# A change to a kernel

A Trainium2 kernel in raw Bass. Each change is traced through the code before it is run; then its result is given, and at the end why.

## The inputs

The reference program's inputs, by name, type and shape:

~~~text
L0_attn_x: float32 [4, 2048, 256]
L0_attn_Wq_down: float32 [256, 1024]
L0_attn_Wk_down: float32 [256, 1024]
L0_attn_Wv_down: float32 [256, 1024]
L0_attn_Wq_up_c: float32 [64, 8]
L0_attn_Wq_up_e: float32 [64, 8]
L0_attn_Wk_up_c: float32 [64, 8]
L0_attn_Wk_up_e: float32 [64, 8]
L0_attn_Wv_up: float32 [64, 16]
L0_attn_Wc: float32 [256, 256]
L0_ffn_Wr: float32 [256, 8]
L0_ffn_br: float32 [8]
L0_ffn_W1: float32 [8, 256, 512]
L0_ffn_b1: float32 [8, 512]
L0_ffn_W2: float32 [8, 512, 256]
L0_ffn_b2: float32 [8, 256]
~~~

## The kernel

This version passes the check below. Parts that the changes do not touch are left out, as marked.

~~~python
from contextlib import ExitStack
import math
import concourse.bass as bass
from concourse import mybir
P = 128
B, T, C = 4, 2048, 256
H, L, DH = 16, 64, 16
DHE = DH // 2
E, F = 8, 512
EPS = 1e-5
TB = 512
TILES = TB // P
CH = T // TB
NB = B * CH
QT = T // P
CC = C // P
HP = H // 2
GH = 4
HG = H // GH
NG = B * HG
VW = DH + 1
PARTS = 2
PRIMED = 1
ALU = mybir.AluOpType
ACT = mybir.ActivationFunctionType
AX = mybir.AxisListType
# ... lines 27 to 32 left out
    def __init__(self, engine, sem, base=0):
        self.engine, self.sem, self.base, self.n = engine, sem, base, 0
# ... lines 35 to 40 left out
        last = nc.vector.bn_stats(stats[:, j, :], x[:, j, :])
# ... lines 42 to 44 left out
        last = nc.vector.bn_aggr(mv[:, j, :], stats[:, j, :])
# ... lines 46 to 51 left out
    for _ in range(3):
# ... lines 53 to 66 left out
    nc.gpsimd.affine_select(out=ident[:, :], in_=ident[:, :], compare_op=ALU.not_equal, fill=1.0, base=0,
                            pattern=[[-1, P]], channel_multiplier=1).then_inc(sem, 1)
# ... lines 69 to 73 left out
    last = NB // 2 - 1
    body(NB - 2, 0, last, lambda: first(NB - 1, 1, last))
    body(NB - 1, 1, last, lambda: None)
def project(nc, x, downs, ups, rope_cos, rope_sin, parts_dram, v_dram):
    NDOWN = 3
    with ExitStack() as ctx:
        def sb(name, shape, dt):
            return ctx.enter_context(nc.sbuf_tensor(name, shape, dt))
        def sem(name):
            return ctx.enter_context(nc.semaphore(name))
        def bank(name):
            return ctx.enter_context(nc.psum_tensor(name, [P, 512], F32))
        ident = sb("ident1", [P, P], F32)
# ... lines 87 to 124 left out
        dve_alone = sem("dve_alone1")
        pool_alone = sem("pool_alone1")
# ... lines 127 to 212 left out
        def _(act):
# ... lines 214 to 223 left out
            def turn_rows(n, u, k):
                for a in range(CC):
                    act.wait_ge(xt_turned, CC * n + a + 1 + PRIMED)
                    nc.scalar.copy(xt_hi[:, u, a, :], ps_t[a][:, :]).then_inc(xt_hi_made, 1)
            def body(n, u, k, start_next):
                act.wait_ge(parts_out[u], k * (4 * 16) + 16 * PRIMED)
                act.wait_ge(v_stored[u], k * 16 + 16 * PRIMED)
                for i in range(2):
                    act.wait_ge(projected, 4 * n + i + 1)
                    nc.scalar.copy(parts[:, u, i, 0, :], ps_p[i][:, :]).then_inc(part1_made, 1)
                act.wait_ge(raw_read, 2 * n + PRIMED)
                for i in range(2):
                    act.wait_ge(projected, 4 * n + i + 3)
                    nc.scalar.copy(raw[:, i, :], ps_p[2 + i][:, :]).then_inc(raw_copied, 1)
                for j in range(2):
                    act.wait_ge(v_projected, 2 * n + j + 1)
                    for s in range(2):
                        last = nc.scalar.copy(
                            v_out[:, u, :, 2 * j + s, :, 0:DH],
                            ps_v[j][:, s * C:(s + 1) * C].rearrange("p (a h d) -> p a h d", a=HG, h=GH))
                    last.then_inc(v_copied, 1)
                start_next()
                for i in range(2):
                    act.wait_ge(turned_made, 2 * n + i + 1)
                    nc.scalar.copy(parts[:, u, 2 + i, 0, :], turned[:, i, :]).then_inc(part1_made, 1)
            pipeline(act, turn_rows, body)
        @block.vector
        def _(dve):
            for s in (raw_read, plain_made, xt_lo_made):
                dve.sem_inc(s, PRIMED)
            def fold_low():
                for m in range(NDOWN):
                    dve.wait_ge(w_hi_made, m + 1)
                    nc.vector.tensor_tensor(out=w_lo[:, m, :, :].rearrange("p a n -> p (a n)"), in0=ps_p[m][:, :],
                                            in1=w_hi[:, m, :, :].bitcast(F32).rearrange("p a n -> p (a n)"),
                                            op=ALU.subtract).then_inc(w_made, 1)
# ... lines 260 to 271 left out
            def body(n, u, k, start_next):
                for a in range(CC):
                    dve.wait_ge(xt_hi_made, CC * n + a + 1)
                    nc.vector.tensor_tensor(out=xt_lo[:, u, a, :], in0=ps_t[a][:, :],
                                            in1=xt_hi[:, u, a, :].bitcast(F32),
                                            op=ALU.subtract).then_inc(xt_lo_made, 1)
                start_next()
                dve.wait_ge(turned_split, 2 * n + PRIMED)
                dve.sem_inc(dve_alone, 1)
                for i in range(2):
                    dve.wait_ge(raw_copied, 2 * n + i + 1 + PRIMED)
                    dve.sem_inc(dve_alone, 1)
                    nc.vector.stream_shuffle(swapped[:, i, :], raw[:, i, :],
                                             [j ^ H for j in range(32)]).then_inc(swap_made, 1)
                    nc.vector.tensor_tensor(out=turned[:, i, :], in0=raw[:, i, :],
                                            in1=cos[:, bass.ds(n % CH * TB, TB)],
                                            op=ALU.mult).then_inc(raw_read, 1)
                for i in range(2):
                    dve.wait_ge(part1_made, 4 * n + i + 1)
                    nc.vector.tensor_tensor(out=parts[:, u, i, 1, :], in0=ps_p[i][:, :],
                                            in1=parts[:, u, i, 0, :].bitcast(F32),
                                            op=ALU.subtract).then_inc(plain_made, 1)
                for i in range(2):
                    dve.wait_ge(raw_read, 2 * n + i + 1 + PRIMED)
                    dve.wait_ge(sine_made, 2 * n + i + 1)
                    nc.vector.tensor_tensor(out=turned[:, i, :], in0=turned[:, i, :],
                                            in1=swapped[:, i, :], op=ALU.add).then_inc(turned_made, 1)
            pipeline(dve, normalise, body)
        @block.tensor
        def _(pe):
# ... lines 302 to 316 left out
            for m in range(NDOWN):
                for a in range(CC):
                    for pair in range(HP):
                        to = ps_p[m][:, a * C:(a + 1) * C]
                        if m < 2:
                            to = to.rearrange("p (f j h) -> p f j h", f=2, j=DHE)[:, :, :, 2 * pair:2 * pair + 2]
                        else:
                            to = to[:, pair * 2 * DH:(pair + 1) * 2 * DH]
                        last = nc.tensor.matmul(to, down_t[:, m, pair, a * P:(a + 1) * P],
# ... lines 326 to 328 left out
                                                skip_group_check=True)
                last.then_inc(folded, 1)
            pe.wait_ge(w_made, NDOWN)
            with pe.Fori(0, NB // 2) as k:
                for u in range(2):
# ... lines 334 to 336 left out
                    for a in range(CC):
                        for j in range(TILES):
                            last = nc.tensor.transpose(ps_t[a][:, j * P:(j + 1) * P],
                                                       xn[:, u, j, a * P:(a + 1) * P], ident[:, :])
                        last.then_inc(xt_turned, 1)
                    pe.wait_ge(xt_lo_made, CC * n + CC + PRIMED)
                    for i, (m, half) in enumerate(PROJ):
                        pe.wait_ge(plain_made if i < 2 else raw_copied, 2 * n + PRIMED)
                        for a in range(CC):
                            cols = slice(half * P, (half + 1) * P)
# ... lines 347 to 352 left out
                        for a in range(CC):
                            cols = slice(j * P, (j + 1) * P)
                            last = three_products(nc, ps_v[j // 2][:, (j % 2) * C:(j % 2 + 1) * C],
                                                  (xt_hi[:, u, a, cols], xt_lo[:, u, a, cols]),
                                                  (w_hi[:, 2, a, :], w_lo[:, 2, a, :]),
                                                  a == 0 and j % 2 == 0, a == CC - 1)
                        if j % 2:
                            last.then_inc(v_projected, 1)
STACK = 3 * DH
ROWS = STACK + PARTS
HALF_ROWS = 64
EARLY = 12
# ... lines 365 to 375 stand in the diff
    while at < len(pieces):
        n = 2 if len(groups) % 2 == 0 else 1
        groups.append(pieces[at:at + n])
        at += n
# ... lines 380 to 404 stand in the diff
        tile_free[tile], issued = start + max(width / clock, 110), start
# ... lines 406 to 427 stand in the diff
            return "columns" if kind == "sum" else "rows"
        def start_of(kind):
# ... lines 430 to 436 stand in the diff
        mode = m
        if kind == "max":
            e = maxes[at]
            at += 1
            plan.append(e)
# ... lines 442 to 453 stand in the diff
            plan.append(("scores", k))
            end = max(columns(h % 2, TB - STEP_LOW[step], ready[kind]) for step, h in groups[k])
            widths = [TB - STEP_LOW[step] for step, _ in groups[k]]
            for w in widths if len(set(widths)) > 1 else [sum(widths)]:
# ... lines 458 to 498 stand in the diff
        def sem(name):
            return ctx.enter_context(nc.semaphore(name))
        q_st = sb("q_st", [P, 2, 2, T], F32R)
        k_st = sb("k_st", [P, 2, 2, T], F32R)
        v_sb = sb("v_sb", [P, 2, QT, GH, VW], F32)
        prob = sb("prob", [P, PROBS * GH, TB], F32)
        out_sb = sb("out_sb", [P, CH, TB], F32)
        y_sb = sb("y_sb", [P, 2, TILES, GH, DH], F32)
        rec = sb("rec", [P, 2, TILES, GH], F32)
        ident = sb("ident2", [P, P], F32)
        causal = sb("causal", [P, TB], F32)
        junk = sb("junk", [P, SLOTS, 2, TB], F32)
        maxes = sb("maxes", [P, GH, QT, CH], F32)
        minus = sb("minus", [P, GH * EARLY], F32)
        minus_rows = sb("minus_rows", [GH * EARLY, PARTS, P], F32R)
        ps_s = [ctx.enter_context(nc.psum_tensor(f"ps_s{i}", [P, 2 - i, 512], F32)) for i in range(2)]
        ps_m = [ctx.enter_context(nc.psum_tensor(f"ps_m{i}", [P, 2, 512], F32)) for i in range(SLOTS)]
        ps_o = ctx.enter_context(nc.psum_tensor("ps_o", [P, 512], F32))
        ident_made = sem("ident_made2")
        causal_made = sem("causal_made")
# ... lines 519 to 525 stand in the diff
        summed = sem("summed")
# ... lines 527 to 535 stand in the diff
        high_made = sem("high_made")
        rows_out = sem("rows_out")
# ... lines 538 to 602 stand in the diff
            nc.gpsimd.memset(maxes[:, :, :, :], NEG).then_inc(maxes_clear, 1)
            nc.gpsimd.memset(causal[:, :], 0.0).then_inc(causal_made, 1)
            pool.wait_ge(causal_made, 1)
            nc.gpsimd.affine_select(out=causal[:, TB - P:TB], in_=causal[:, TB - P:TB], compare_op=ALU.is_ge,
                                    fill=NEG, base=0, pattern=[[-1, P]],
# ... lines 608 to 666 stand in the diff
                                                   ALU.max)
                w = piece_width(qt, kc)
                for i in range(2):
                    last = nc.vector.tensor_tensor_reduce(junk[:, slot, i, 0:w], bank[:, i, 0:w],
# ... lines 671 to 812 stand in the diff
SLOT_TILES = TOP * B * T // P + E
CLEAR = 8
def mix(nc, x, y_dram, wc, wr, br, w1, w2, w_sb, logits, xn_dram, x1_dram, xs_dram):
    w_hi, w_lo = w_sb
    with ExitStack() as ctx:
        def sb(name, shape, dt):
            return ctx.enter_context(nc.sbuf_tensor(name, shape, dt))
        def sem(name):
            return ctx.enter_context(nc.semaphore(name))
        def bank(name):
            return ctx.enter_context(nc.psum_tensor(name, [P, 512], F32))
        ident = sb("ident3", [P, P], F32)
# ... lines 825 to 830 left out
        yt = sb("yt", [P, 1, CC, TB], F32)
# ... lines 832 to 855 left out
        dve_alone = sem("dve_alone3")
        sp_alone = sem("sp_alone3")
        pool_alone = sem("pool_alone3")
        pe_alone = sem("pe_alone3")
# ... lines 860 to 894 left out
            def load(n, u):
                sp.dma_start(y_in[:, u, :, :], y_v[n, :, :, :]).then_inc(y_loaded[u], 16)
                sp.dma_start(x_in[:, u, :, :], x_v[n, :, :, :]).then_inc(y_loaded[u], 16)
# ... lines 898 to 940 left out
        def _(pool):
# ... lines 942 to 944 left out
            with pool.Fori(0, NB // 2) as k:
                def split(i):
                    chunk = W_PER_LOOP * k + (i % W_PER_LOOP) + (i // W_PER_LOOP) * (NB // 2 * W_PER_LOOP)
                    pool.wait_ge(raw_in, 16 * 2 * W_PER_LOOP * (k + 1))
                    pool.sem_inc(pool_alone, 1)
# ... lines 950 to 1049 left out
def dispatch(nc, logits, tile_numbers, slots, shares, expert_of, xn_dram, xs_dram):
    NT = NB * TILES
    with ExitStack() as ctx:
        def sb(name, shape, dt=F32):
            return ctx.enter_context(nc.sbuf_tensor(name, shape, dt))
        def sem(name):
            return ctx.enter_context(nc.semaphore(name))
# ... lines 1057 to 1069 left out
        tiles = sb("tiles", [P, E])
        ends = [sb(f"ends{i}", [P, E]) for i in range(2)]
        base = sb("base", [P, E])
        slot = sb("slot", [P, NT])
# ... lines 1074 to 1082 left out
        step = sem("gate_step")
# ... lines 1084 to 1090 left out
        pool_alone = sem("pool_alone4")
        sp_alone = sem("sp_alone4")
        dve_alone = sem("dve_alone4")
# ... lines 1094 to 1221 left out
        def sem(name):
            return ctx.enter_context(nc.semaphore(name))
# ... lines 1224 to 1227 left out
        ident = sb("ident5", [P, P])
        rows = sb("rows", [P, 2, C])
# ... lines 1230 to 1238 left out
        rows_in = [sem(f"rows_in{u}") for u in range(2)]
# ... lines 1240 to 1249 left out
        y_stored = [sem(f"ys_stored{u}") for u in range(2)]
        pe_alone = sem("pe_alone5")
        sp_alone = sem("sp_alone5")
        dve_alone = sem("dve_alone5")
# ... lines 1254 to 1270 left out
            def load(s, u):
                sp.dma_start(rows[:, u, :], xs_v[s, :, :]).then_inc(rows_in[u], 16)
# ... lines 1273 to 1421 left out
        def sem(name):
            return ctx.enter_context(nc.semaphore(name))
# ... lines 1424 to 1428 left out
        copied = sem("slots_copied6")
# ... lines 1430 to 1434 left out
        sp_alone, pool_alone, dve_alone = sem("sp_alone6"), sem("pool_alone6"), sem("dve_alone6")
# ... lines 1436 to 1441 left out
            def load(n, u):
                sp.dma_start(acc[:, u, :, :], x1_v[n, :, :, :]).then_inc(x1_in[u], 16)
# ... lines 1444 to 1482 left out
            def body(n, u, k, start_next):
                start_next()
                dve.wait_ge(x1_in[u], 16 * (k + 1))
                dve.sem_inc(dve_alone, 1)
                dve.wait_ge(shares_copied, n + 1)
                dve.sem_inc(dve_alone, 1)
                dve.wait_ge(gathered[u], GATHERS * (k + 1))
                dve.sem_inc(dve_alone, 1)
                for i in range(TOP):
                    for j in range(TILES):
                        last = nc.vector.scalar_tensor_tensor(
                            out=acc[:, u, j, :], in0=found[:, u, i, j, :], scalar=block_shares[:, u, i, j:j + 1],
                            in1=acc[:, u, j, :], op0=ALU.mult, op1=ALU.add)
                    if i == 0:
                        last.then_inc(half_made, 1)
                        dve.wait_ge(half_made, n + 1)
                        dve.sem_inc(dve_alone, 1)
                last.then_inc(acc_made, 1)
# ... lines 1501 to 1503 left out
    v_dram = nc.dram_tensor("v_dram", (HG, P, B * T // P, GH, VW), F32).ap()
    minus_dram = [nc.dram_tensor(f"minus_dram{late}", (PARTS, GH, n, P), F32).ap()
                  for late, n in enumerate((EARLY, QT - EARLY))]
    y_dram = nc.dram_tensor("y_dram", (B * T, C), F32).ap()
# ... lines 1508 to 1546 left out
~~~

## The check

Each version is built for the chip and then run in the instruction-level simulator with its race detector on. The run must end, and the outputs must be finite and agree with the reference within bounds. A version can fail by a data race, a semaphore race, a deadlock, NaN or inf, wrong values, a read of memory that it has not written, or a refusal by the build. The simulator fills memory that was never written with NaN and refuses most reads of bytes that still belong to an earlier tile.

## Change 1, to the kernel above

~~~diff
--- before.py
+++ after.py
@@ -365,11 +365,12 @@
 NEG = -3.0e38
 SLOTS = 2
 PROBS = 6
-AHEAD = 6
 DEEP = 4
+AHEAD = 2
 HOLD = {"max": -180, "scores": -300, "sum": 0, "turn_out": 0}
-STEP_LIST = [(c, kt) for c in range(CH) for kt in range((c + 1) * TILES)]
-STEP_LOW = [max(0, kt - c * TILES) * P for c, kt in STEP_LIST]
+STEP_LIST = [(w, c, kt) for w in range(NG) for c in range(CH) for kt in range((c + 1) * TILES)]
+STEP_LOW = [max(0, kt - c * TILES) * P for _, c, kt in STEP_LIST]
+NSTEP = len(STEP_LIST) // NG
 def score_groups():
     pieces = [(s, h) for s in range(len(STEP_LIST)) for h in range(GH)]
     groups, at = [], 0
@@ -380,25 +381,24 @@
     return groups
 def piece_width(qt, kc):
     return TB if kc < qt // TILES else (qt % TILES + 1) * P
-def attention_plan(groups):
-    def pieces(tiles):
-        return [("max", qt, pair, kc) for qt in tiles for pair in range(2) for kc in range(qt // TILES + 1)]
-    late = [e + (False,) for e in pieces(range(EARLY, QT))]
-    early = [e + (True,) for e in pieces(range(EARLY))]
-    late_ahead = [e[:4] + (True,) for e in late[:AHEAD]]
-    maxes = late[AHEAD:] + [("chain", True)] + early[:2] + [("turn_max", True)] + early[2:] + [
-        ("chain", False)] + late_ahead[:2] + [("turn_max", False)] + late_ahead[2:]
-    ring = 2
-    covers = [max(k for k, g in enumerate(groups) if any(s == step for step, _ in g))
-              for s in range(len(STEP_LIST))]
-    clock = 2.25
+def max_list():
+    turns = [(w, late) for w in range(NG) for late in (False, True)]
+    out = []
+    for i, (w, late) in enumerate(turns):
+        tiles = range(EARLY, QT) if late else range(EARLY)
+        pieces = [("max", w, qt, pair, kc) for qt in tiles for pair in range(2) for kc in range(qt // TILES + 1)]
+        turn = [("turn_max",) + turns[i - 1]] if i else []
+        out += pieces[:AHEAD] + turn + pieces[AHEAD:] + [("chain", w, late)]
+    return out + [("turn_max",) + turns[-1]]
+def attention_plan(groups, covers):
+    maxes = max_list()
+    clock = 2.4
     plan, mode, issued, tile_free = [], "rows", 0.0, [0.0, 0.0]
     vector = scalar = pool = 0.0
-    taken, exp_end = [0.0] * SLOTS, [0.0] * ring
-    outs, exp_done, masked = [], [], {}
+    taken, exp_end = [0.0] * SLOTS, [0.0] * 2
+    outs, exp_done, masked, rows = [], [], {}, {}
     k = s = at = 0
-    copied = rows_ready = 0.0
-    late_ready = math.inf
+    copied = chain_end = 0.0
     def columns(tile, width, ready):
         nonlocal issued
         start = max(tile_free[tile], ready + 127, issued)
@@ -406,22 +406,24 @@
         return tile_free[tile] + 159
     while k < len(groups) or s < len(STEP_LIST) or at < len(maxes) or outs:
         if at < len(maxes) and maxes[at][0] == "chain":
-            vector = rows_ready = max(taken[-1] + 30, vector - 85) + 354
+            vector = chain_end = max(taken[-1] + 30, vector - 85) + 354
             plan.append(maxes[at])
             at += 1
             continue
         ready = {}
         if at < len(maxes):
-            ready["max"] = max(taken[-SLOTS], rows_ready if maxes[at][0] == "turn_max" else 0.0) + 53
+            ready["max"] = max(taken[-SLOTS], chain_end if maxes[at][0] == "turn_max" else 0.0) + 53
         if k < len(groups):
             newest = groups[k][-1][0]
-            if newest < s + DEEP and (STEP_LIST[newest][0] < CH - 1 or late_ready < math.inf):
-                ready["scores"] = max(exp_end[-ring] + 53, late_ready if STEP_LIST[newest][0] == CH - 1 else 0.0)
-        if s < len(STEP_LIST) and k > covers[s]:
-            ready["sum"] = max(exp_done[covers[s]] + 53, masked.get(s, 0.0) + 60,
-                               copied + 53 if STEP_LIST[s][1] == 0 else 0.0)
+            w, c, _ = STEP_LIST[newest]
+            placed = rows.get((w, c == CH - 1))
+            if newest < s + DEEP and placed is not None:
+                ready["scores"] = max(exp_end[-2] + 53, placed)
+        if s < len(STEP_LIST) and k > covers[s][-1]:
+            ready["sum"] = max(exp_done[covers[s][-1]] + 53, masked.get(s, 0.0) + 60,
+                               copied + 53 if STEP_LIST[s][2] == 0 else 0.0)
         if outs:
-            ready["turn_out"] = max(copied, taken[-SLOTS]) + 53
+            ready["turn_out"] = max(outs[0][1], taken[-SLOTS]) + 53
         def mode_of(kind):
             if kind == "turn_out" or kind == "max" and maxes[at][0] == "turn_max":
                 return "whole"
@@ -430,7 +432,8 @@
             m = mode_of(kind)
             drained = issued if m == mode == "rows" else max(tile_free)
             return max(drained + (100 if m != mode else 0), ready[kind] + (127 if m == "rows" else 60))
-        kind = min(ready, key=lambda key: start_of(key) + HOLD[key])
+        hold = dict(HOLD, turn_out=-2000 if len(outs) > 1 else HOLD["turn_out"])
+        kind = min(ready, key=lambda key: start_of(key) + hold[key])
         start, m = start_of(kind), mode_of(kind)
         if m != "rows" or mode != "rows":
             tile_free[:], issued = [start, start], start
@@ -442,12 +445,11 @@
             if e[0] == "turn_max":
                 tile_free[:] = [start + 60, start + 60]
                 vector = max(start + 260, vector - 85) + 543
-                if e[1]:
-                    late_ready = vector + 6500
+                rows[e[1:]] = vector + 6500
             else:
-                w = piece_width(e[1], e[3])
+                w = piece_width(e[2], e[4])
                 end = max(columns(0, w, ready[kind]), columns(1, w, ready[kind]))
-                vector = max(end + 42, vector - 85) + (2 * w * 1.049 + 148 if e[3] < e[1] // TILES else
+                vector = max(end + 42, vector - 85) + (2 * w * 1.049 + 148 if e[4] < e[2] // TILES else
                                                        2 * (w * 1.045 + 152) - 83)
             taken.append(vector)
         elif kind == "scores":
@@ -458,41 +460,36 @@
                 scalar = max(end + 42, scalar - 108) + 0.834 * w + 170
             exp_end.append(scalar)
             exp_done.append(scalar)
-            for step, (c, kt) in enumerate(STEP_LIST):
-                if covers[step] == k and kt >= c * TILES:
-                    pool = masked[step] = max(scalar + 60, pool) + 816
+            for step, h in groups[k]:
+                if STEP_LIST[step][2] >= STEP_LIST[step][1] * TILES and h % 2:
+                    pool = masked[step] = max(scalar + 60, pool) + 408
             k += 1
         elif kind == "sum":
             plan.append(("sum", s))
             end = start + 4 * (TB - STEP_LOW[s]) / clock + 28
             tile_free[:], issued = [end, end], end
             if STEP_LOW[s] == (TILES - 1) * P:
-                outs.append(STEP_LIST[s][0])
                 scalar = copied = max(end + 217, scalar - 108) + 592
+                outs.append((s // NSTEP * CH + STEP_LIST[s][1], copied))
             s += 1
         else:
-            plan.append(("turn_out", outs.pop(0)))
+            plan.append(("turn_out", outs.pop(0)[0]))
             tile_free[:], issued = [start + 430, start + 430], start + 430
             vector = max(start + 630, vector - 85) + 700
             taken.append(vector)
-    return plan, early, late_ahead
+    return plan
 def attend(nc, parts_dram, v_dram, minus_dram, y_dram):
     GROUPS = score_groups()
-    PLAN, EARLY_PIECES, LATE_AHEAD = attention_plan(GROUPS)
-    NSTEP = len(STEP_LIST)
-    NGROUP = len(GROUPS)
-    COVERS = [[max(k for k, g in enumerate(GROUPS) if (s, h) in g) for h in range(GH)] for s in range(NSTEP)]
-    TAKES = ("max", "turn_max", "turn_out")
-    NRING = sum(e[0] in TAKES for e in PLAN)
-    NDIAG = 2 * QT
-    assert NRING % SLOTS == 0
-    NEARLY = len(EARLY_PIECES) + 1
-    RING0 = NEARLY + AHEAD
-    assert RING0 % SLOTS == 1
-    CHAIN_STEPS = 1
+    NPIECE = len(STEP_LIST) * GH
+    COVERS = [[0] * GH for _ in STEP_LIST]
+    for k, g in enumerate(GROUPS):
+        for s, h in g:
+            COVERS[s][h] = k
+    PLAN = attention_plan(GROUPS, COVERS)
     LOADS = 13
-    def freed(s):
-        return s - PROBS + 1 if s >= PROBS else max(q for q in range(NSTEP) if q % PROBS == s % PROBS) + 1 - NSTEP
+    DIAGS = [0]
+    for s, (_, c, kt) in enumerate(STEP_LIST):
+        DIAGS.append(DIAGS[-1] + (2 if kt >= c * TILES else 0))
     with ExitStack() as ctx:
         def sb(name, shape, dt):
             return ctx.enter_context(nc.sbuf_tensor(name, shape, dt))
@@ -519,7 +516,7 @@
         ones_made = sem("ones_made")
         maxes_clear = sem("maxes_clear")
         banks_clear = sem("banks_clear")
-        loaded = sem("loaded")
+        loaded = [sem(f"loaded{u}") for u in range(2)]
         scores_made = sem("scores_made")
         exp_made = sem("exp_made")
         masked = sem("masked")
@@ -527,9 +524,6 @@
         out_copied = sem("out_copied")
         y_stored = [sem(f"y_stored{i}") for i in range(2)]
         rec_made = sem("rec_made")
-        pe_alone = sem("pe_alone2")
-        dve_alone = sem("dve_alone2")
-        pool_alone = sem("pool_alone2")
         piece_made = sem("piece_made")
         piece_taken = sem("piece_taken")
         minus_made = sem("minus_made")
@@ -538,65 +532,57 @@
         rows_in = sem("rows_in")
         parts_v = parts_dram.rearrange("t s f j (g pr par) n -> t s f j g pr par n", pr=2, par=2)
         block = ctx.enter_context(nc.Block())
-        def windows(eng, body):
-            for w in range(NG):
-                body(w, w % 2, w == NG - 1)
-        def plan_of(last):
+        def plan_with_ring():
             ring = 0
             for e in PLAN:
-                if last and (e[0] == "max" and e[4] or e[0] in ("chain", "turn_max") and not e[1]):
-                    continue
                 yield e, ring
-                ring += e[0] in TAKES
+                ring += e[0] in ("max", "turn_max", "turn_out")
+        def turn_number(w, late):
+            return 2 * w + (1 if late else 0)
         @block.sync
         def _(sp):
-            for i in range(2):
-                sp.sem_inc(y_stored[i], 16 * PRIMED)
-            sp.sem_inc(rows_in, 32 * PRIMED)
-            def load(g, u):
-                b, hg = g // HG, g % HG
+            def load(g):
+                b, hg, u = g // HG, g % HG, g % 2
                 for i, (of_q, of_k) in enumerate(((0, 0), (0, 1), (1, 0))):
                     for par in range(2):
                         rows = slice(par * HALF_ROWS + i * DH, par * HALF_ROWS + (i + 1) * DH)
                         for to, t, of in ((q_st, 0, of_q), (k_st, 1, of_k)):
                             sp.dma_start(to[rows, u, :, :].bitcast(F32),
-                                         parts_v[t, of, :, :, bass.ds(hg, 1), :, par, bass.ds(b * T, T)].rearrange(
-                                             "f j g pr n -> (f j) (g pr) n")).then_inc(loaded, 16)
+                                         parts_v[t, of, :, :, hg:hg + 1, :, par, b * T:(b + 1) * T].rearrange(
+                                             "f j g pr n -> (f j) (g pr) n")).then_inc(loaded[u], 16)
                 sp.dma_start(v_sb[:, u, :, :, :].rearrange("p k h d -> p (k h d)"),
-                             v_dram[hg, :, bass.ds(b * QT, QT), :, :].rearrange("p k h d -> p (k h d)")
-                             ).then_inc(loaded, 16)
-            def place_minus(u, late, number):
+                             v_dram[hg, :, b * QT:(b + 1) * QT, :, :].rearrange("p k h d -> p (k h d)")
+                             ).then_inc(loaded[u], 16)
+            def place_minus(w, late):
                 lo, n = (EARLY, QT - EARLY) if late else (0, EARLY)
                 sp.dma_start(minus_dram[late][:, :, :, :].rearrange("s h k n -> (h k) s n"),
                              minus_rows[0:GH * n, :, :].bitcast(F32)).then_inc(rows_out, 16)
-                sp.wait_ge(rows_out, 16 * number)
+                sp.wait_ge(rows_out, 16 * (turn_number(w, late) + 1))
                 from_v = minus_dram[late].rearrange("s (pr par) k n -> s pr par (k n)", par=2)
                 for par in range(2):
                     rows = slice(par * HALF_ROWS + STACK, par * HALF_ROWS + ROWS)
-                    sp.dma_start(q_st[rows, u, :, lo * P:(lo + n) * P].bitcast(F32),
+                    sp.dma_start(q_st[rows, w % 2, :, lo * P:(lo + n) * P].bitcast(F32),
                                  from_v[:, :, par, :]).then_inc(rows_in, 16)
             sp.wait_ge(ones_made, 2)
-            load(0, 0)
-            sp.wait_ge(piece_taken, NEARLY + SLOTS * PRIMED)
-            place_minus(0, False, 1)
-            def body(w, u, last):
-                if not last:
-                    sp.wait_ge(summed, NSTEP * w + PROBS * PRIMED)
-                    load(w + 1, 1 - u)
-                for e, ring in plan_of(last):
-                    if e[0] == "turn_max":
-                        sp.wait_ge(piece_taken, RING0 + NRING * w + ring + 1 + SLOTS * PRIMED)
-                        place_minus(u if e[1] else 1 - u, e[1], 2 * w + (2 if e[1] else 3))
-                    elif e[0] == "turn_out":
-                        c = e[1]
-                        sp.wait_ge(piece_taken, RING0 + NRING * w + ring + 1 + SLOTS * PRIMED)
-                        to = y_dram[bass.ds((w // HG) * T + c * TB, TB), bass.ds((w % HG) * (GH * DH), GH * DH)]
-                        sp.dma_start(to.rearrange("(j p) n -> p j n", p=P),
-                                     y_sb[:, c % 2, :, :, :].rearrange("p j h d -> p j (h d)")
-                                     ).then_inc(y_stored[c % 2], 16)
-            windows(sp, body)
+            load(0)
+            load(1)
+            for e, ring in plan_with_ring():
+                if e[0] == "turn_max":
+                    sp.wait_ge(piece_taken, ring + 1)
+                    place_minus(e[1], e[2])
+                elif e[0] == "turn_out":
+                    w, c = e[1] // CH, e[1] % CH
+                    sp.wait_ge(piece_taken, ring + 1)
+                    to = y_dram[(w // HG) * T + c * TB:(w // HG) * T + (c + 1) * TB,
+                                (w % HG) * (GH * DH):(w % HG + 1) * (GH * DH)]
+                    sp.dma_start(to.rearrange("(j p) n -> p j n", p=P),
+                                 y_sb[:, c % 2, :, :, :].rearrange("p j h d -> p j (h d)")
+                                 ).then_inc(y_stored[c % 2], 16)
+                elif e[0] == "sum" and (e[1] + 1) % NSTEP == 0 and (e[1] + 1) // NSTEP + 1 < NG:
+                    sp.wait_ge(summed, e[1] + 1)
+                    load((e[1] + 1) // NSTEP + 1)
             for i in range(2):
-                sp.wait_ge(y_stored[i], 16 * (NG * CH // 2 + PRIMED))
+                sp.wait_ge(y_stored[i], 16 * (NG * CH // 2))
         @block.gpsimd
         def _(pool):
             make_identity(nc, pool, ident, ident_made)
@@ -608,59 +594,48 @@
                                     channel_multiplier=1).then_inc(causal_made, 1)
             pool.wait_ge(causal_made, 2)
             nc.gpsimd.memset(k_st[32:64, :, :, :].bitcast(F32), 1.0).then_inc(ones_made, 1)
-            def body(w, u, last):
-                diag = 0
-                for s, (c, kt) in enumerate(STEP_LIST):
-                    r = kt - c * TILES
-                    if r < 0:
-                        continue
-                    for pair in range(2):
-                        pool.wait_ge(exp_made, NGROUP * w + COVERS[s][2 * pair + 1] + 1 + 2 * PRIMED)
-                        pool.sem_inc(pool_alone, 1)
-                        at = (s % PROBS) * GH + 2 * pair
-                        tile = prob[:, at:at + 2, r * P:(r + 1) * P]
-                        nc.gpsimd.affine_select(out=tile, in_=tile, compare_op=ALU.is_ge, fill=0.0, base=0,
-                                                pattern=[[0, 2], [1, P]],
-                                                channel_multiplier=-1).then_inc(masked, 1)
-                        diag += 1
-                assert diag == NDIAG
-            windows(pool, body)
+            for s, (_, c, kt) in enumerate(STEP_LIST):
+                r = kt - c * TILES
+                if r < 0:
+                    continue
+                for pair in range(2):
+                    pool.wait_ge(exp_made, COVERS[s][2 * pair + 1] + 1)
+                    at = (s % PROBS) * GH + 2 * pair
+                    tile = prob[:, at:at + 2, r * P:(r + 1) * P]
+                    nc.gpsimd.affine_select(out=tile, in_=tile, compare_op=ALU.is_ge, fill=0.0, base=0,
+                                            pattern=[[0, 2], [1, P]], channel_multiplier=-1).then_inc(masked, 1)
         @block.scalar
         def _(act):
-            act.sem_inc(exp_made, 2 * PRIMED)
-            act.sem_inc(out_copied, PRIMED)
-            def body(w, u, last):
-                for e, _ in plan_of(last):
-                    if e[0] == "scores":
-                        k = e[1]
-                        bank = ps_s[k % 2]
-                        act.wait_ge(summed, NSTEP * w + freed(GROUPS[k][-1][0]) + PROBS * PRIMED)
-                        act.wait_ge(scores_made, NGROUP * w + k + 1)
-                        at = (GROUPS[k][0][0] % PROBS) * GH + GROUPS[k][0][1]
-                        lows = [STEP_LOW[s] for s, _ in GROUPS[k]]
-                        if len(lows) == 2 and lows[0] != lows[1]:
-                            for i, lo in enumerate(lows):
-                                last_exp = nc.scalar.activation(prob[:, at + i, lo:TB], bank[:, i, lo:TB], ACT.Exp,
-                                                                scale=DH ** -0.5)
-                        else:
-                            n, lo = len(lows), lows[0]
-                            last_exp = nc.scalar.activation(prob[:, at:at + n, lo:TB], bank[:, 0:n, lo:TB], ACT.Exp,
+            for e in PLAN:
+                if e[0] == "scores":
+                    k = e[1]
+                    bank = ps_s[k % 2]
+                    newest = GROUPS[k][-1][0]
+                    if newest >= PROBS:
+                        act.wait_ge(summed, newest - PROBS + 1)
+                    act.wait_ge(scores_made, k + 1)
+                    at = (GROUPS[k][0][0] % PROBS) * GH + GROUPS[k][0][1]
+                    lows = [STEP_LOW[s] for s, _ in GROUPS[k]]
+                    if len(lows) == 2 and lows[0] != lows[1]:
+                        for i, lo in enumerate(lows):
+                            last_exp = nc.scalar.activation(prob[:, at + i, lo:TB], bank[:, i, lo:TB], ACT.Exp,
                                                             scale=DH ** -0.5)
-                        last_exp.then_inc(exp_made, 1)
-                    elif e[0] == "sum" and STEP_LIST[e[1]][1] == (STEP_LIST[e[1]][0] + 1) * TILES - 1:
-                        s = e[1]
-                        act.wait_ge(summed, NSTEP * w + s + 1 + PROBS * PRIMED)
-                        nc.scalar.copy(out_sb[:, STEP_LIST[s][0], :], ps_o[:, :]).then_inc(out_copied, 1)
-            windows(act, body)
+                    else:
+                        n, lo = len(lows), lows[0]
+                        last_exp = nc.scalar.activation(prob[:, at:at + n, lo:TB], bank[:, 0:n, lo:TB], ACT.Exp,
+                                                        scale=DH ** -0.5)
+                    last_exp.then_inc(exp_made, 1)
+                elif e[0] == "sum" and STEP_LOW[e[1]] == (TILES - 1) * P:
+                    act.wait_ge(summed, e[1] + 1)
+                    nc.scalar.copy(out_sb[:, STEP_LIST[e[1]][1], :], ps_o[:, :]).then_inc(out_copied, 1)
         @block.vector
         def _(dve):
-            dve.sem_inc(piece_taken, SLOTS * PRIMED)
             nc.vector.memset(ps_o[:, :], 0.0).then_inc(banks_clear, 1)
             nc.vector.memset(k_st[96:128, :, :, :].bitcast(F32), 1.0).then_inc(ones_made, 1)
             dve.wait_ge(causal_made, 2)
             dve.wait_ge(maxes_clear, 1)
             def take(e, slot):
-                _, qt, pair, kc = e[:4]
+                _, _, qt, pair, kc = e
                 bank = ps_m[slot]
                 if kc < qt // TILES:
                     return nc.vector.tensor_reduce(maxes[:, 2 * pair:2 * pair + 2, qt, kc], bank[:, :, :], AX.X,
@@ -671,142 +646,108 @@
                                                           causal[:, TB - w:TB], 1.0, NEG, ALU.add, ALU.max,
                                                           maxes[:, 2 * pair + i, qt, kc:kc + 1])
                 return last
-            def collect(late):
-                lo, n = (EARLY, QT - EARLY) if late else (0, EARLY)
-                m = minus[:, 0:GH * n].rearrange("p (h n) -> p h n", h=GH)
-                nc.vector.tensor_reduce(m, maxes[:, :, lo:lo + n, :], AX.X, ALU.max,
-                                        negate=True).then_inc(minus_made, 1)
-            def copy_minus(bank, late, number):
-                n = GH * (QT - EARLY if late else EARLY)
-                nc.vector.tensor_copy(minus_rows[0:n, 0, :], bank[0:n, 0, 0:P]).then_inc(high_made, 1)
-                dve.wait_ge(high_made, number)
-                nc.vector.tensor_tensor(out=minus_rows[0:n, 1, :], in0=bank[0:n, 0, 0:P],
-                                        in1=minus_rows[0:n, 0, :].bitcast(F32),
-                                        op=ALU.subtract).then_inc(piece_taken, 1)
-            for i, e in enumerate(EARLY_PIECES):
-                dve.wait_ge(piece_made, i + 1)
-                take(e, i % SLOTS).then_inc(piece_taken, 1)
-            dve.wait_ge(piece_taken, len(EARLY_PIECES) + SLOTS * PRIMED)
-            collect(False)
-            dve.wait_ge(piece_made, NEARLY)
-            copy_minus(ps_m[len(EARLY_PIECES) % SLOTS], False, 1)
-            for i, e in enumerate(LATE_AHEAD, NEARLY):
-                dve.wait_ge(piece_made, i + 1)
-                take(e, i % SLOTS).then_inc(piece_taken, 1)
-            def body(w, u, last):
-                for e, ring in plan_of(last):
-                    n = RING0 + NRING * w + ring
-                    slot = (RING0 + ring) % SLOTS
-                    if e[0] == "max":
-                        dve.wait_ge(piece_made, n + 1)
-                        if e[3] == e[1] // TILES:
-                            dve.sem_inc(dve_alone, 1)
-                        take(e, slot).then_inc(piece_taken, 1)
-                    elif e[0] == "chain":
-                        dve.wait_ge(piece_taken, n + SLOTS * PRIMED)
-                        collect(e[1])
-                    elif e[0] == "turn_max":
-                        dve.wait_ge(piece_made, n + 1)
-                        k = 2 * w + (1 if e[1] else 2)
-                        dve.wait_ge(rows_in, 32 * k + 32 * PRIMED)
-                        copy_minus(ps_m[slot], e[1], k + 1)
-                    elif e[0] == "turn_out":
-                        c = e[1]
-                        src = ps_m[slot][:, 0, :].rearrange("p (j h d) -> p j h d", j=TILES, h=GH)
-                        dve.wait_ge(piece_made, n + 1)
-                        nc.vector.reciprocal(rec[:, c % 2, :, :], src[:, :, :, DH]).then_inc(rec_made, 1)
-                        dve.wait_ge(rec_made, CH * w + c + 1)
-                        dve.wait_ge(y_stored[c % 2], 16 * (2 * w + c // 2) + 16 * PRIMED)
-                        nc.vector.tensor_tensor(out=y_sb[:, c % 2, :, :, :], in0=src[:, :, :, 0:DH],
-                                                in1=rec[:, c % 2, :, :].unsqueeze(3).broadcast_to([P, TILES, GH, DH]),
-                                                op=ALU.mult).then_inc(piece_taken, 1)
-            windows(dve, body)
+            for e, ring in plan_with_ring():
+                slot = ring % SLOTS
+                if e[0] == "max":
+                    dve.wait_ge(piece_made, ring + 1)
+                    take(e, slot).then_inc(piece_taken, 1)
+                elif e[0] == "chain":
+                    lo, n = (EARLY, QT - EARLY) if e[2] else (0, EARLY)
+                    m = minus[:, 0:GH * n].rearrange("p (h n) -> p h n", h=GH)
+                    dve.wait_ge(piece_taken, ring)
+                    nc.vector.tensor_reduce(m, maxes[:, :, lo:lo + n, :], AX.X, ALU.max,
+                                            negate=True).then_inc(minus_made, 1)
+                elif e[0] == "turn_max":
+                    j = turn_number(e[1], e[2])
+                    n = GH * (QT - EARLY if e[2] else EARLY)
+                    bank = ps_m[slot]
+                    dve.wait_ge(piece_made, ring + 1)
+                    if j:
+                        dve.wait_ge(rows_in, 32 * j)
+                    nc.vector.tensor_copy(minus_rows[0:n, 0, :], bank[0:n, 0, 0:P]).then_inc(high_made, 1)
+                    dve.wait_ge(high_made, j + 1)
+                    nc.vector.tensor_tensor(out=minus_rows[0:n, 1, :], in0=bank[0:n, 0, 0:P],
+                                            in1=minus_rows[0:n, 0, :].bitcast(F32),
+                                            op=ALU.subtract).then_inc(piece_taken, 1)
+                elif e[0] == "turn_out":
+                    c, made = e[1] % 2, e[1] // 2
+                    src = ps_m[slot][:, 0, :].rearrange("p (j h d) -> p j h d", j=TILES, h=GH)
+                    dve.wait_ge(piece_made, ring + 1)
+                    nc.vector.reciprocal(rec[:, c, :, :], src[:, :, :, DH]).then_inc(rec_made, 1)
+                    dve.wait_ge(rec_made, e[1] + 1)
+                    if made:
+                        dve.wait_ge(y_stored[c], 16 * made)
+                    nc.vector.tensor_tensor(out=y_sb[:, c, :, :, :], in0=src[:, :, :, 0:DH],
+                                            in1=rec[:, c, :, :].unsqueeze(3).broadcast_to([P, TILES, GH, DH]),
+                                            op=ALU.mult).then_inc(piece_taken, 1)
         @block.tensor
         def _(pe):
-            pe.sem_inc(summed, PROBS * PRIMED)
             pe.wait_ge(ident_made, 2)
             pe.wait_ge(ones_made, 2)
             pe.wait_ge(banks_clear, 1)
             def half(par, rows):
                 return slice(par * HALF_ROWS, par * HALF_ROWS + rows)
-            def piece(e, bank, u):
-                _, qt, pair, kc = e[:4]
-                w = piece_width(qt, kc)
-                for i in range(2):
-                    last = nc.tensor.matmul(bank[:, i, 0:w], q_st[half(i, STACK), u, pair, qt * P:(qt + 1) * P],
-                                            k_st[half(i, STACK), u, pair, kc * TB:kc * TB + w], start=True, stop=True)
-                return last
-            def turn_max(bank, late):
-                n = GH * (QT - EARLY if late else EARLY)
-                return nc.tensor.transpose(bank[0:n, 0, 0:P], minus[:, 0:n], ident[:, :])
-            pe.wait_ge(loaded, LOADS * 16)
-            for i, e in enumerate(EARLY_PIECES):
-                pe.wait_ge(piece_taken, i + 1)
-                piece(e, ps_m[i % SLOTS], 0).then_inc(piece_made, 1)
-            pe.wait_ge(minus_made, 1)
-            pe.wait_ge(piece_taken, len(EARLY_PIECES) + 1)
-            turn_max(ps_m[len(EARLY_PIECES) % SLOTS], False).then_inc(piece_made, 1)
-            for i, e in enumerate(LATE_AHEAD, NEARLY):
-                pe.wait_ge(piece_taken, i + 1)
-                piece(e, ps_m[i % SLOTS], 0).then_inc(piece_made, 1)
-            def body(w, u, last):
-                ahead = False
-                late_waited = False
-                for e, ring in plan_of(last):
-                    n = RING0 + NRING * w + ring
-                    slot = (RING0 + ring) % SLOTS
-                    if e[0] == "scores":
-                        k = e[1]
-                        if k == 0:
-                            pe.wait_ge(rows_in, 32 * (2 * w + 1) + 32 * PRIMED)
-                        if STEP_LIST[GROUPS[k][-1][0]][0] == CH - 1 and not late_waited:
-                            pe.wait_ge(rows_in, 32 * (2 * w + 2) + 32 * PRIMED)
-                            late_waited = True
-                        pe.wait_ge(exp_made, NGROUP * w + (k - 1 if k else 0) + 2 * PRIMED)
-                        for i, (s, h) in enumerate(GROUPS[k]):
-                            c, kt = STEP_LIST[s]
-                            lo = STEP_LOW[s]
-                            mm = nc.tensor.matmul(ps_s[k % 2][:, i, lo:TB],
-                                                  k_st[half(h % 2, ROWS), u, h // 2, kt * P:(kt + 1) * P],
-                                                  q_st[half(h % 2, ROWS), u, h // 2, c * TB + lo:(c + 1) * TB],
+            loads_seen = rows_seen = 0
+            for e, ring in plan_with_ring():
+                slot = ring % SLOTS
+                if e[0] == "scores":
+                    k = e[1]
+                    w, c, _ = STEP_LIST[GROUPS[k][-1][0]]
+                    placed = turn_number(w, c == CH - 1) + 1
+                    if placed > rows_seen:
+                        pe.wait_ge(rows_in, 32 * placed)
+                        rows_seen = placed
+                    if k >= 2:
+                        pe.wait_ge(exp_made, k - 1)
+                    for i, (s, h) in enumerate(GROUPS[k]):
+                        w, c, kt = STEP_LIST[s]
+                        lo = STEP_LOW[s]
+                        mm = nc.tensor.matmul(ps_s[k % 2][:, i, lo:TB],
+                                              k_st[half(h % 2, ROWS), w % 2, h // 2, kt * P:(kt + 1) * P],
+                                              q_st[half(h % 2, ROWS), w % 2, h // 2, c * TB + lo:(c + 1) * TB],
+                                              start=True, stop=True)
+                    mm.then_inc(scores_made, 1)
+                elif e[0] == "sum":
+                    s = e[1]
+                    w, c, kt = STEP_LIST[s]
+                    r = kt - c * TILES
+                    lo = STEP_LOW[s]
+                    if kt == 0 and w + c > 0:
+                        pe.wait_ge(out_copied, CH * w + c)
+                    pe.wait_ge(exp_made, COVERS[s][GH - 1] + 1)
+                    if r >= 0:
+                        pe.wait_ge(masked, DIAGS[s + 1])
+                    for h in range(GH):
+                        mm = nc.tensor.matmul(ps_o[32 * h:32 * h + VW, lo:TB], v_sb[:, w % 2, kt, h, :],
+                                              prob[:, (s % PROBS) * GH + h, lo:TB], start=(kt == 0),
+                                              stop=(r == TILES - 1), skip_group_check=True)
+                    mm.then_inc(summed, 1)
+                else:
+                    if e[0] == "chain":
+                        continue
+                    if ring >= SLOTS:
+                        pe.wait_ge(piece_taken, ring - SLOTS + 1)
+                    if e[0] == "max":
+                        _, w, qt, pair, kc = e
+                        if w + 1 > loads_seen:
+                            pe.wait_ge(loaded[w % 2], LOADS * 16 * (w // 2 + 1))
+                            loads_seen = w + 1
+                        wide = piece_width(qt, kc)
+                        for i in range(2):
+                            mm = nc.tensor.matmul(ps_m[slot][:, i, 0:wide],
+                                                  q_st[half(i, STACK), w % 2, pair, qt * P:(qt + 1) * P],
+                                                  k_st[half(i, STACK), w % 2, pair, kc * TB:kc * TB + wide],
                                                   start=True, stop=True)
-                        mm.then_inc(scores_made, 1)
-                    elif e[0] == "sum":
-                        s = e[1]
-                        c, kt = STEP_LIST[s]
-                        r = kt - c * TILES
-                        lo = STEP_LOW[s]
-                        if kt == 0:
-                            pe.wait_ge(out_copied, CH * w + c + PRIMED)
-                        pe.wait_ge(exp_made, NGROUP * w + COVERS[s][GH - 1] + 1 + 2 * PRIMED)
-                        if r >= 0:
-                            pe.wait_ge(masked, NDIAG * w + 2 * (c * TILES + r) + 2)
-                        for h in range(GH):
-                            mm = nc.tensor.matmul(ps_o[32 * h:32 * h + VW, lo:TB], v_sb[:, u, kt, h, :],
-                                                  prob[:, (s % PROBS) * GH + h, lo:TB], start=(kt == 0),
-                                                  stop=(r == TILES - 1), skip_group_check=True)
-                        mm.then_inc(summed, 1)
-                    elif e[0] == "turn_out":
-                        c = e[1]
-                        pe.wait_ge(out_copied, CH * w + c + 1 + PRIMED)
-                        pe.wait_ge(piece_taken, n + 1)
-                        pe.sem_inc(pe_alone, 1)
+                    elif e[0] == "turn_max":
+                        n = GH * (QT - EARLY if e[2] else EARLY)
+                        pe.wait_ge(minus_made, turn_number(e[1], e[2]) + 1)
+                        mm = nc.tensor.transpose(ps_m[slot][0:n, 0, 0:P], minus[:, 0:n], ident[:, :])
+                    else:
+                        pe.wait_ge(out_copied, e[1] + 1)
                         for j in range(TILES):
                             mm = nc.tensor.transpose(ps_m[slot][:, 0, j * P:(j + 1) * P],
-                                                     out_sb[:, c, j * P:(j + 1) * P], ident[:, :])
-                        mm.then_inc(piece_made, 1)
-                    elif e[0] == "max":
-                        if e[4] and not ahead:
-                            pe.wait_ge(loaded, LOADS * 16 * (w + 2))
-                            ahead = True
-                        pe.wait_ge(piece_taken, n + 1)
-                        piece(e, ps_m[slot], 1 - u if e[4] else u).then_inc(piece_made, 1)
-                    elif e[0] == "turn_max":
-                        pe.wait_ge(minus_made, 2 * w + (2 if e[1] else 3))
-                        pe.wait_ge(piece_taken, n + 1)
-                        pe.sem_inc(pe_alone, 1)
-                        turn_max(ps_m[slot], e[1]).then_inc(piece_made, 1)
-            windows(pe, body)
+                                                     out_sb[:, e[1] % CH, j * P:(j + 1) * P], ident[:, :])
+                    mm.then_inc(piece_made, 1)
 WCH = 512
 W_PER_LOOP = 2
 TOP = 2
~~~

### Trace

1. The hunks, in order.
 - Constants: `AHEAD` becomes 2. `STEP_LIST` gains a window `w` (8 windows x 40 = 320 steps), with `NSTEP` = 40.
 - Planner: `max_list` spans all windows. `attention_plan` gets `covers`, a `rows` dict and tuples in `outs`.
 - `attend` head: `COVERS` and `DIAGS` become global. `NRING`, `RING0` and `freed` go.
 - Semaphores: `loaded` becomes a pair, and the three `*_alone2` go.
 - SP: `load(0)`, `load(1)`, then one walk of the plan.
 - Pool, ACT, DVE, PE: one walk each, priming removed, `ring` now global. They touch `q_st`, `k_st`, `v_sb`, `prob`, `out_sb`, `minus`, `minus_rows`, `ps_s`, `ps_m`, `ps_o`.

2. Names and planner. Pieces are `("max", w, qt, pair, kc)`. `take` unpacks five fields, and `piece_width(e[2], e[4])` picks qt and kc. `rows[e[1:]]` is keyed `(w, late)` and read as `(w, c == CH - 1)`, which agrees. Could `min(ready, ...)` see an empty dict? If scores stop at `newest < s + DEEP`, all groups of step s are already planned, so the sum is ready. If scores lack `placed`, a max entry remains. It never empties.

3. Group and slot wrap. There are 1280 pieces in groups of 2, 1, 2, 1; two-piece groups begin at an index divisible by 3. Can one begin at head 3 of a step with s % 6 == 5, running `prob[:, at:at + n]` past slot 24? That index is 24t + 23, which leaves 2 modulo 3. It cannot. The last group is 1278 and 1279, number 852, even, on the two-bank `ps_s[0]`. Odd groups hold one piece, matching `ps_s[1]`.

4. `prob` reuse. ACT does `wait_ge(summed, newest - PROBS + 1)`. For newest = 6 it waits 1, the end of sum 0, which used slot 0; for 319 it waits 314, sum 313, slot 1 = 319 % 6. Planning keeps newest < s + 4, so the awaited sum stands earlier in the plan. Pool waits for the odd head's group, and PE waits `DIAGS[s + 1]`: steps 0 to 3 give 2, 4, 6, 8, step 40 gives 34. Pool runs in step order, so the counts match.

5. `ps_s`. PE waits `exp_made >= k - 1` for k >= 2, so group k - 2, on the same tile, has been read. Groups 0 and 1 have no predecessor.

6. Ring. PE waits `piece_taken >= ring - 1`, and DVE waits `piece_made >= ring + 1`. Ring 2 waits 1: slot 0 was released by ring 0. `chain` waits `piece_taken >= ring`, meaning all earlier takes, and does not count in the ring. `junk` and `rec` are rewritten only after a `piece_made` that itself follows an earlier take, so those writes are ordered.

7. `minus` and `maxes`. Chain j writes `minus` while transpose j - 1 may still read? Turn j - 1 stands after the first two pieces of turn j, hence before chain j, and DVE has waited its `piece_made`. The two ahead pieces write the other qt range from the one the chain reads. The range's next rewrite is one turn later, after a PE round trip through `minus_made`. Closed.

8. `minus_rows`, `minus_dram`. DVE waits `rows_in >= 32 * j`, so every previous placement has landed before `minus_rows` changes. SP issues placement j only after that take, so `rows_in` increments of placement j cannot fill an earlier wait. `rows_out` is waited at j + 1 after each store. The Trainium skill's DMA page warns that two DMAs in flight on one semaphore can satisfy a partial count; here each wait names the full sum of what was issued.

9. Loads. `load(0)` and `load(1)` use separate semaphores, 13 x 16 = 208 each. `load(2)` follows `summed >= 40`. Window 0's last sum stands after its scores on PE, and after `turn_max(0, True)` and so after its max pieces. The Trainium skill's TensorE page says matmuls complete in program order, so `q_st`, `k_st` and `v_sb` are free. PE waited 208 on `loaded[0]` earlier, so `load(2)` cannot help that wait. The load covers rows 0-47 of each half, so the ones at 48-49 of `k_st` survive; loading waits `ones_made >= 2`, so the memsets cannot overwrite loaded rows.

10. Placements into `q_st`. `place_minus(w, ...)` writes rows 48-49, which max matmuls (48 rows) do not read. For w = 2 the old readers are window 0's scores, closed by `load(2)` and the summed wait on SP. The late placement writes columns from 12 x 128, disjoint from early scores.

11. A deadlock through loading? PE waits `loaded[0] >= 416` at the first max of window 2, while SP issues `load(2)` only at the plan entry of sum 39. The planner has no explicit rule for this: if max pieces ran a whole window ahead, PE would block before sum 39. Rough rates from its own formulas: vector per window is 48 full pieces at 1222 and 32 diagonal ones near 890, about 80 to 87 us after overlaps. Scalar is 69632 elements x 0.834 = 58 us plus about 107 group overheads, near 70 us. Scores are favoured (-300 against -180).

12. Following that: late scores of window w start about 6.5 us after its late turn, possibly with some backlog, and need about 30 us. Meanwhile 80 pieces of window w + 1 take about 85 us. Sum 39 should therefore land about halfway through window 1's pieces. PE per step is near 1.8 us against a 2.1 us budget, so the lag should not grow by a window. This closes by estimate, not by a guard line.

13. Other cross-queue order. Apart from step 11's case, every wait in these walks names the same or an earlier plan entry: turn_out's `out_copied >= e + 1`, `rows_in` for scores, `y_stored[c] >= 16 * made`. SP, ACT, DVE and PE walk the same list and Pool runs in step order, so no cycle appears beyond step 11's case.

14. `out_sb`. ACT overwrites `out_sb[:, c, :]` for window w + 1; are the transposes of window w's c finished? The copy waits `summed >= s + 1`, and PE is in order, so it suffices that the turn_out is planned earlier. Two pending outputs get hold -2000, and the same c returns only four outputs later. `ps_o` restarts after `out_copied >= CH * w + c`, the number of earlier copies.

15. Stores. `e[1] % 2` equals c % 2 since CH = 4. Item 2 waits 16, the store of item 0. The final wait, 16 x 16 per parity, equals 32 stores over two.

16. Removed `sem_inc(*_alone)`. The waits beside them remain. The old prologue already ran a transpose after two plain waits and diagonal takes after one, so those operand forms stood without the increments. Bank count stays 3 + 4 + 1 = 8, and no buffer grew.

17. Weighing. No fault is found. The riskiest new access is `load(w + 2)` over a live window buffer, closed by `sp.wait_ge(summed, e[1] + 1)`. The residual danger is the planner letting max of window w + 2 precede the last sum of w, a deadlock, which the rate estimate makes unlikely. The forecast is a pass.

Verdict before the run: it passes the check (chance of passing: 77 in 100).

### Result

The version passed the check.

## Why change 1 passed

A near version failed with a semaphore race:

~~~text
SemaphoreRace: PE (I-11663) waits for semaphore $140 loaded >= 208, which can be met by SP (I-1167) (incremented it to 16), SP (I-1168) (incremented it to 32), SP (I-1169) (incremented it to 48), SP (I-1170) (incremented it to 64), SP (I-1171) (incremented it to 80), SP (I-1172) (incremented it to 96), SP (I-1173) (incremented it to 112), SP (I-1174) (incremented it to 128), SP (I-1175) (incremented it to 144), SP (I-1176) (incremented it to 160), SP (I-1177) (incremented it to 176), SP (I-1178) (incremented it to 192), SP (I-1179) (incremented it to 208) and also by SP (I-1180) (incremented it to 224), SP (I-1181) (incremented it to 240), SP (I-1182) (incremented it to 256), SP (I-1183) (in [cut]
~~~

From that version to this one:

~~~diff
--- before.py
+++ after.py
@@ -517,5 +517,5 @@
         maxes_clear = sem("maxes_clear")
         banks_clear = sem("banks_clear")
-        loaded = sem("loaded")
+        loaded = [sem(f"loaded{u}") for u in range(2)]
         scores_made = sem("scores_made")
         exp_made = sem("exp_made")
@@ -550,8 +550,8 @@
                             sp.dma_start(to[rows, u, :, :].bitcast(F32),
                                          parts_v[t, of, :, :, hg:hg + 1, :, par, b * T:(b + 1) * T].rearrange(
-                                             "f j g pr n -> (f j) (g pr) n")).then_inc(loaded, 16)
+                                             "f j g pr n -> (f j) (g pr) n")).then_inc(loaded[u], 16)
                 sp.dma_start(v_sb[:, u, :, :, :].rearrange("p k h d -> p (k h d)"),
                              v_dram[hg, :, b * QT:(b + 1) * QT, :, :].rearrange("p k h d -> p (k h d)")
-                             ).then_inc(loaded, 16)
+                             ).then_inc(loaded[u], 16)
             def place_minus(w, late):
                 lo, n = (EARLY, QT - EARLY) if late else (0, EARLY)
@@ -731,5 +731,5 @@
                         _, w, qt, pair, kc = e
                         if w + 1 > loads_seen:
-                            pe.wait_ge(loaded, LOADS * 16 * (w + 1))
+                            pe.wait_ge(loaded[w % 2], LOADS * 16 * (w // 2 + 1))
                             loads_seen = w + 1
                         wide = piece_width(qt, kc)
~~~

The easiest place to break was the start of the load pipeline. SP now issues `load(0)` and `load(1)` back to back, so 26 DMAs can be in flight at once. PE's first wait needs only the 13 of window 0.

In the near version all 26 increment one `loaded`. The message shows PE's `loaded >= 208` reachable by I-1167 to I-1179, which is 13 x 16 = 208, and also by I-1180 onward. Those are likely the DMAs of `load(1)`; the list is cut.

The passing version uses `loaded[u]`, and PE waits `loaded[w % 2]` for `LOADS * 16 * (w // 2 + 1)`. Window 1 therefore cannot add to window 0's count. The next load on the same semaphore, `load(2)`, follows `sp.wait_ge(summed, e[1] + 1)` with value 40. PE reaches that sum only after its 208 wait.

The deciding rule is in the message: a wait must not be reachable by an increment it did not count, unless that increment is ordered after the wait or after the increments the wait counted. The DMA skill page agrees, since two DMAs in flight on one semaphore can fill each other's counts.

In the earlier kernel one `loaded` was safe: `load(0)` was followed by `sp.wait_ge(piece_taken, NEARLY + SLOTS * PRIMED)`, so PE had passed 208 before `load(1)` was issued.

On a chip. No chip run of this version is shown, and a pass in the simulator leaves that open.

The trace in hindsight. Step 9 decided it: separate semaphores, 208 each, and `load(2)` held back by 40 sums.

False steps, with one (step 4) that is true but stops short of the end; all but step 7 come from a wrong window count:
- Step 1: "8 windows x 40 = 320". `NG = B * HG` is 4 x 4 = 16, giving 640 steps.
- Step 3: "1280 pieces", "number 852". There are 2560 pieces; the last group is 1706, holding only piece 2559.
- Step 4: "for 319 it waits 314" is true, but 319 is not the last step: step 639 waits 634, sum 633, both slot 3.
- Step 15: "16 x 16 per parity, equals 32 stores". It is 16 x 32 = 512 and 64 stores.
- Step 7: "next rewrite is one turn later". It is turn j + 2.

Steps 11, 12 and 14 rested on planner estimates; the pass settles those orders for this plan.

To carry over. When a change issues two loads back to back ahead of one consumer, check that the consumer's wait cannot be filled by the second load's increments. If it can, give each buffer in flight its own semaphore, and check that its next load is issued only after the earlier wait has passed or after the increments that wait counted.
